# A change to a kernel

A Trainium2 kernel in raw Bass. Each change is traced through the code before it is run; then its result is given, and at the end why.

## The inputs

From the reference program:

~~~python
kernel_name = 'mk_sandwich_d1_jaxref_r4_69f4ca'
~~~

The reference program's inputs, by name, type and shape:

~~~text
L0_attn_x: float32 [32, 512, 256]
L0_attn_Wq: float32 [256, 256]
L0_attn_bq: float32 [256]
L0_attn_Wk: float32 [256, 64]
L0_attn_bk: float32 [64]
L0_attn_Wv: float32 [256, 64]
L0_attn_bv: float32 [64]
L0_attn_Wo: float32 [256, 256]
L0_attn_bo: float32 [256]
L0_ffn_gate_w: float32 [256, 16]
L0_ffn_gate_b: float32 [16]
L0_ffn_shared_wg: float32 [256, 128]
L0_ffn_shared_wu: float32 [256, 128]
L0_ffn_shared_wd: float32 [128, 256]
L0_ffn_experts_wg: float32 [16, 256, 128]
L0_ffn_experts_wu: float32 [16, 256, 128]
L0_ffn_experts_wd: float32 [16, 128, 256]
~~~

## The kernel

This version passes the check below. Parts that the changes do not touch are left out, as marked.

~~~python
from contextlib import ExitStack
import numpy as np
import concourse.bass as bass
from concourse import mybir
F32 = mybir.dt.float32
BF16 = mybir.dt.bfloat16
I32 = mybir.dt.int32
U32 = mybir.dt.uint32
ALU = mybir.AluOpType
ACT = mybir.ActivationFunctionType
AX_X = mybir.AxisListType.X
P = 128
B, T, D = 32, 512, 256
NT = T // P
NC = D // P
H, G, DH = 16, 4, 16
HG = H // G
E, I = 16, 128
# ... lines 19 to 27 left out
SPLIT_AT = EARLY_FINALS = 20
TILES = [(n * T * 2 + E * (P - 1)) // P for n in (SPLIT_AT, B - SPLIT_AT)]
ALL_TILES = sum(TILES)
STRIDE = max(SPLIT_AT, B - SPLIT_AT) * T + P
LIST = E * STRIDE + P
# ... lines 33 to 40 stand in the diff
RSQRT_SEED = float(0x5F3759DF)
MAX_UNITS = [(0, 0, 4, 128, 128), (1, 0, 4, 256, 256), (2, 0, 2, 384, 512), (2, 2, 2, 384, 512),
             (3, 0, 2, 512, 512), (3, 2, 2, 512, 512)]
EXP_UNITS = [(0, h, 1) for h in range(HG)] + [(1, h, 1) for h in range(HG)] + [(2, 0, 2), (2, 2, 2), (3, 0, 4)]
# ... lines 45 to 71 left out
SIDE = {
# ... lines 73 to 105 left out
    "plan_limits": (1, 6),
# ... lines 107 to 120 left out
    order = []
# ... lines 122 to 150 left out
def count_of(steps):
    numbers = {}
    for c in TURNS:
        for _, step, arg, ahead in TURN:
# ... lines 155 to 160 left out
def first_of_tail(steps, numbers):
    return min(numbers[step, arg, c + ahead] for c in (B, B + 1) for _, step, arg, ahead in TURN
               if step in steps and has(step, c + ahead))
D_TAIL = first_of_tail(FOR_DVE, D_NO)
# ... lines 165 to 171 stand in the diff
TAIL_TILES = {(B, 0): [7, 8, 9, 10], (B, 1): list(range(11)), (B, 2): list(range(11)), (B, 3): list(range(11)),
              (B + 1, 0): list(range(11)), (B + 1, 1): list(range(5))}
def tail_tiles():
    slots = [(c, (g, e)) for (c, g), es in TAIL_TILES.items() for e in es]
    return {slot: t for t, slot in enumerate(slots)}
TILE_IN = tail_tiles()
class Pause:
    def __init__(self, eng, cell, zeros=None, done=None):
        self.eng, self.cell, self.zeros, self.done = eng, cell[:, 0:1], zeros, done
    def __call__(self, number=None, later=False):
        if self.done is None:
            self.eng.memset(self.cell, 0.0)
            return
        if later:
            self.eng.wait_ge(self.done, number)
        self.eng.tensor_tensor(self.cell, self.zeros, self.zeros, ALU.add).then_inc(self.done, 1)
class Steps:
    def __init__(self, eng, sem, per):
        self.eng, self.sem, self.per = eng, sem, per
    def begin(self, n):
        self.base, self.c = self.per * n, 0
    def did(self, ins):
        ins.then_inc(self.sem, 1)
        self.c += 1
    def settle(self):
        self.eng.wait_ge(self.sem, self.base + self.c)
# ... lines 198 to 208 left out
def rsqrt_refine(dve, steps, out, work):
    for _ in range(3):
# ... lines 211 to 214 left out
        steps.did(dve.scalar_tensor_tensor(out=out, in0=work[0], scalar=1.5, in1=out, op0=ALU.add, op1=ALU.mult))
# ... lines 216 to 219 left out
def layer(nc, a, out):
    ctx = ExitStack()
    with ctx:
        def sb(name, shape, dt=F32):
            return ctx.enter_context(nc.sbuf_tensor(name, shape, dt))
        def sem(name):
            return ctx.enter_context(nc.semaphore(name))
# ... lines 227 to 231 left out
        sorted_dram = [dram(f"sorted_dram{k}", [LIST, ROW]) for k in range(2)]
        y_dram = dram("y_dram", [2 * TOKENS + ALL_TILES * P, D])
# ... lines 234 to 237 left out
        rope = sb("rope", [P, 4, T])
# ... lines 239 to 242 left out
        wgu = sb("wgu", [P, E + 1, NC, 2 * I])
# ... lines 244 to 248 left out
        before = sb("before", [P, P], BF16)
        ones_bf = sb("ones_bf", [P, P], BF16)
        iota_e = sb("iota_e", [P, E])
# ... lines 252 to 259 stand in the diff
        weights_in = sem("weights_in")
        consts = sem("consts")
        experts_in = sem("experts_in")
# ... lines 263 to 269 stand in the diff
def programs(nc, a, out, v):
    (q_stack_dram, k_stack_dram, h2_dram, sorted_dram) = (
        v[n] for n in ("q_stack_dram", "k_stack_dram", "h2_dram", "sorted_dram"))
    (wq, wkv, bq, bk, rope, wo, bo, gate_w, act_bias, wgu, wd) = (
        v[n] for n in ("wq", "wkv", "bq", "bk", "rope", "wo", "bo", "gate_w", "act_bias", "wgu", "wd"))
    (ident, ident_bf, mask_max, mask_exp, before, ones_bf, iota_e, token) = (
# ... lines 276 to 283 stand in the diff
    with ctx:
        def sb(name, shape, dt=F32):
            return ctx.enter_context(nc.sbuf_tensor(name, shape, dt))
        def psum(name, shape):
            return ctx.enter_context(nc.psum_tensor(name, shape, F32))
        def sem(name):
            return v["keep"].enter_context(nc.semaphore(name))
# ... lines 291 to 316 left out
        h2 = sb("h2", [P, 2, NT, ROW])
# ... lines 318 to 326 left out
        top_at = sb("top_at", [P, NT, 8], U32)
        expert = sb("expert", [P, NT, 2])
# ... lines 329 to 333 left out
        slot = [sb(f"slot{k}", [P, NT, 2], U32) for k in range(2)]
        routed_pos = sb("routed_pos", [P, NT, 2])
        tile_ends, tiles_of, jumps, spare = (sb(n, [P, E]) for n in ("tile_ends", "tiles_of", "jumps", "spare"))
        tiles_i = sb("tiles_i", [P, E], I32)
        past, jumped = sb("past", [P, TQ, E]), sb("jumped", [P, TQ, E])
# ... lines 339 to 371 left out
        plan_steps, planned = sem("plan_steps"), sem("planned")
# ... lines 373 to 376 left out
    block = v["keep"].enter_context(nc.Block())
    @block.sync
    def _(sp):
        tile_turn, rest_of_experts = sync_experts(sp)
        loads = [(wq[:, :, :, :].rearrange("p c o n -> p c (o n)"), a["wq"].rearrange("(c p) n -> p c n", p=P)),
                 (wkv[:, :, :], a["wkv"].rearrange("(c p) n -> p c n", p=P)),
                 (bq[:, :], a["bq"]), (bk[:, :], a["bk"]), (rope[:, :, :], a["rope"])]
# ... lines 384 to 388 left out
        for dst, src in loads:
            sp.dma_start(dst, src).then_inc(weights_in, 16)
        assert len(loads) == N_LOADS
        def load_expert(e):
            if e >= 1:
                sp.wait_ge(doubled, e + 1)
            gate, up, down = (a["eg"][e], a["eu"][e], a["ed"][e]) if e < E else (a["sg"], a["su"], a["sd"])
            sp.dma_start(wgu[:, e, :, 0:I], gate.rearrange("(c p) n -> p c n", p=P)).then_inc(experts_in, 16)
            sp.dma_start(wgu[:, e, :, I:], up.rearrange("(c p) n -> p c n", p=P)).then_inc(experts_in, 16)
            sp.dma_start(wd[:, e, :], down).then_inc(experts_in, 16)
        def store_parts(b, unit):
# ... lines 400 to 404 left out
            for part in range(PARTS):
                if unit < 2:
                    half = slice(unit * DH // 2, (unit + 1) * DH // 2)
                    dst = q_stack_dram[b % 2, Q_BLOCKS[part], half].rearrange("k d h t -> (d h) k t")
# ... lines 409 to 414 left out
                sp.dma_start(dst, src.unsqueeze(1).to_broadcast([src.shape[0], copies, T])) \
# ... lines 416 to 442 left out
        for c in TURNS:
            for at, step, arg, ahead in TURN:
# ... lines 445 to 460 left out
                if at == SIDE["store_q1"] and exists(c + 2):
                    store_parts(c + 2, 1)
                if at == SIDE["store_k"] and exists(c + 2):
# ... lines 464 to 474 stand in the diff
    def _(pool):
        prepare_experts, tile_turn, rest_of_experts = gpsimd_experts(pool)
        pause = Pause(pool, pool_cell, zero_col[0:1, 0:1], paused)
        pool.memset(ident[:, :], 0.0).then_inc(consts, 1)
        pool.memset(ident_bf[:, :], 0.0).then_inc(consts, 1)
        pool.memset(mask_max[:, :], 0.0).then_inc(consts, 1)
        pool.memset(mask_exp[:, :], 0.0).then_inc(consts, 1)
        pool.memset(before[:, :], 0.0).then_inc(consts, 1)
        pool.memset(ones_bf[:, :], 1.0).then_inc(consts, 1)
        pool.memset(zero_col[:, :], 0.0).then_inc(consts, 1)
        pool.memset(counts[:, NT, :], 0.0).then_inc(consts, 1)
        pool.memset(zero_heads[:, :, :], 0.0).then_inc(consts, 1)
        pool.memset(eps[:, :], EPS).then_inc(consts, 1)
        pool.memset(minus_half[:, :], -0.5).then_inc(consts, 1)
        pool.wait_ge(consts, 11)
        for m in (ident, ident_bf):
            pool.affine_select(out=m[:, :], in_=m[:, :], compare_op=ALU.not_equal, fill=1.0, base=0,
                               pattern=[[-1, P]], channel_multiplier=1).then_inc(consts, 1)
        pool.affine_select(out=mask_max[:, :], in_=mask_max[:, :], compare_op=ALU.is_ge, fill=MASKED,
                           base=0, pattern=[[-1, P]], channel_multiplier=1).then_inc(consts, 1)
        pool.affine_select(out=mask_exp[:, :], in_=mask_exp[:, :], compare_op=ALU.is_ge, fill=MASKED,
                           base=0, pattern=[[1, P]], channel_multiplier=-1).then_inc(consts, 1)
        pool.affine_select(out=before[:, :], in_=before[:, :], compare_op=ALU.is_ge, fill=1.0,
                           base=0, pattern=[[-1, P]], channel_multiplier=1).then_inc(consts, 1)
# ... lines 499 to 506 stand in the diff
        pool.iota(token[:, :], pattern=[[P, NT]], base=0, channel_multiplier=1,
                  allow_small_or_imprecise_dtypes=True).then_inc(consts, 1)
        def split(b, unit, stage):
# ... lines 510 to 521 left out
            if stage:
                k = stage - 1
                steps.did(pool.tensor_tensor(parts[k], r, zero_col[0:n, :].to_broadcast([n, T]), ALU.add))
                steps.settle()
                steps.did(pool.tensor_tensor(parts[2] if k == 1 else r, r, parts[k], ALU.subtract))
            elif unit == 0:
                steps.did(pool.tensor_tensor(r, roped_q[:, 0, 0, :], roped_q[:, 1, 1, :], ALU.subtract))
# ... lines 529 to 532 left out
        def split_max(b, pair):
# ... lines 534 to 545 left out
            steps.did(pool.tensor_tensor(negmax_rest[:, :, :], src, parts[0], ALU.subtract))
# ... lines 547 to 549 left out
            steps.did(pool.tensor_tensor(parts[2], negmax_rest[:, :, :], parts[1], ALU.subtract))
            steps.end()
        def root(kind, b, used):
# ... lines 553 to 572 left out
                root_steps_of.settle()
                pool.tensor_tensor(h2_std[:, b, :], var[:, :], out, ALU.mult)
                pool.tensor_tensor(h2_mean[:, b, :], moments[:, kind, :, 0], zero_heads[:, 0, 0:NT], ALU.add)
            root_steps_of.did(pool.tensor_tensor(guess[:, :], moments[:, kind, :, 0], out, ALU.mult))
# ... lines 577 to 590 stand in the diff
                pause(b, b >= 1)
            for k in range(2):
                pool.indirect_dma_start(
                    out=sorted_dram[b // SPLIT_AT][:, :], in_=h2[:, k, j, :], in_offset=None,
                    out_offset=bass.IndirectOffsetOnAxis(ap=slot[b % 2][:, j, k:k + 1], axis=0),
                ).then_inc(scattered[b % 2], 16)
        def divide(b, g):
# ... lines 598 to 601 left out
            pool.tensor_tensor(heads[:, :, g % 2 * DH:(g % 2 + 1) * DH], by_token[:, :, 0:DH],
                               inverse[:, :].unsqueeze(2).to_broadcast([P, T // 32, DH]), ALU.mult) \
                .then_inc(heads_ready, 1)
        root_steps_of = Steps(pool, root_steps, 0)
        root_steps_of.base = root_steps_of.c = 0
        for c in TURNS:
            for at, step, arg, ahead in TURN:
# ... lines 609 to 613 left out
                if step != "side":
                    continue
                if exists(c - 2):
# ... lines 617 to 624 stand in the diff
                    if at == SIDE["root_proj"]:
                        root(LN_PROJ, c - 1, proj_normed)
                    if at == SIDE["root_2"]:
# ... lines 628 to 630 left out
                if exists(c + 2) and c + 2 > 0:
# ... lines 632 to 636 left out
                            split(c + 2, 1, stage)
                    for stage in range(3):
                        if at == SIDE["split2" + "abc"[stage]]:
# ... lines 640 to 646 stand in the diff
    def _(pe):
        tile_turn, rest_of_experts = tensor_experts(pe)
        pe.wait_ge(consts, N_CONSTS)
# ... lines 650 to 691 left out
        def for_dve(step, arg, b):
# ... lines 693 to 696 left out
            if step in ("qe", "kk"):
                if step == "qe" and arg == 0:
                    if b == 0:
                        pe.wait_ge(weights_in, 16 * N_LOADS)
# ... lines 701 to 717 left out
            elif step == "pl":
                part = PLAN_AT.index(b)
                pe.wait_ge(planned, part + 1)
                for w in ((0, 1), (2,))[arg]:
                    for q in range(TQ):
                        at = (w % 2 * TQ + q) * P
                        ins = pe.transpose(ps[:, at:at + P], tile_plan[:, part, w, q:q + 1].to_broadcast([P, P]),
                                           ident[:, :])
            ins.then_inc(d_full, 1)
        def for_act(step, arg, b):
# ... lines 728 to 739 left out
            elif step == "rg":
                pe.wait_ge(doubled, 1)
# ... lines 742 to 760 left out
        for c in TURNS:
            for at, step, arg, ahead in TURN:
                b = c + ahead
                if step == "side" and (c, at) in TILE_IN:
                    tile_turn(TILE_IN[c, at])
# ... lines 766 to 771 left out
                elif step == "P":
                    weigh(b, *arg)
                elif step in FOR_DVE:
# ... lines 775 to 781 stand in the diff
    def _(act):
        tile_turn, rest_of_experts = scalar_experts(act)
        def double_weights(e):
            act.wait_ge(experts_in, 16 * 3 * (e + 1))
            act.activation(wgu[:, e], wgu[:, e], ACT.Copy, scale=2.0).then_inc(doubled, 1)
# ... lines 787 to 824 left out
        def take_v_t(b):
            number = D_NO["kk", 0, b]
            if b == 0:
                act.wait_ge(weights_in, 16 * N_LOADS)
# ... lines 829 to 831 left out
        def normalise(kind, dst, src, b, part, done):
# ... lines 833 to 837 left out
            if part:
                ins.then_inc(done, 1)
        for c in TURNS:
            for at, step, arg, ahead in TURN:
                b = c + ahead
                if step == "side":
                    if c == -3 and at == (3, 10):
                        act.wait_ge(weights_in, 16 * N_LOADS)
                        act.activation(gate_w[:, :, :], gate_w[:, :, :], ACT.Copy, scale=2.0).then_inc(doubled, 1)
# ... lines 847 to 859 left out
                    if (c, at) in TILE_IN:
                        tile_turn(TILE_IN[c, at])
                elif not exists(b):
                    continue
                elif step == "E":
                    exp(b, *arg)
                elif step in FOR_ACT:
# ... lines 867 to 873 stand in the diff
    def _(dve):
        take_plan, split_rows, tile_turn, rest_of_experts = vector_experts(dve)
        pause = Pause(dve, dve_cell)
        dve.memset(ks[KR:P, :, :, :], 1.0).then_inc(stack_ones, 1)
        dve.wait_ge(consts, N_CONSTS)
# ... lines 879 to 899 left out
        def reduce_max(b, g, u):
# ... lines 901 to 907 left out
            dve.tensor_reduce(negmax[:, g // 2, j, at:at + nh], src, AX_X, ALU.max, negate=True) \
                .then_inc(d_taken, 1)
        def take(step, arg, b):
# ... lines 911 to 913 left out
            if step == "qe":
                if arg == 0 and b == 0:
                    dve.wait_ge(weights_in, 16 * N_LOADS)
                if arg == 0 and b >= 1:
                    dve.wait_ge(split_steps, SPLITS * (3 * b - 2) + 1)
                dve.scalar_tensor_tensor(out=roped_q[:, arg, :, :], in0=ps.unsqueeze(1).to_broadcast([P, 2, T]),
                                         scalar=bq[:, arg:arg + 1], in1=rope[:, 0:2, :],
                                         op0=ALU.add, op1=ALU.mult).then_inc(d_taken, 1)
            elif step == "kk":
# ... lines 923 to 925 left out
                for dst, src, k in ((roped_k[:, 0, :], both, 2), (roped_k[even, 1, :], odd, 3)):
                    dve.scalar_tensor_tensor(out=dst, in0=ps[src, :], scalar=bk[src, :], in1=rope[src, k, :],
                                             op0=ALU.add, op1=ALU.mult)
                dve.wait_ge(v_t_ready, b + 1)
                dve.scalar_tensor_tensor(out=roped_k[odd, 1, :], in0=ps[even, :], scalar=bk[even, :],
                                         in1=rope[even, 3, :], op0=ALU.add, op1=ALU.mult).then_inc(d_taken, 1)
            elif step == "op":
                dve.tensor_tensor(proj[:, 2 * arg:2 * arg + 2, :], ps.rearrange("p (j n) -> p j n", j=2),
                                  bo[:, :].unsqueeze(1).to_broadcast([P, 2, D]), ALU.add) \
# ... lines 935 to 963 left out
        def name_choice(b):
# ... lines 965 to 970 left out
            route.did(dve.tensor_copy(expert[:, :, :], top_at[:, :, 0:2]))
            route.did(dve.reciprocal(top_sum[:, :], top_sum[:, :]))
        def weigh_choice(b):
            route.settle()
            for k in range(2):
                route.did(dve.tensor_tensor(h2[:, k, :, D + 1], top[:, :, k], top_sum[:, :], ALU.mult))
                route.did(dve.tensor_scalar(h2[:, k, :, D].bitcast(I32), token[:, :], 2.0, float(k),
                                           ALU.mult, ALU.add))
            for k in range(2):
                route.did(dve.tensor_tensor(onehot[:, :, k, :], iota_e[:, :].unsqueeze(1).to_broadcast([P, NT, E]),
                                           expert[:, :, k].unsqueeze(2).to_broadcast([P, NT, E]),
# ... lines 982 to 985 left out
        def first_split(unit):
# ... lines 987 to 989 left out
            first = Steps(dve, split_steps, 3 * SPLITS)
            first.begin(0)
            first.c = SPLITS * unit
            first.settle()
            if unit == 0:
                dve.wait_ge(d_taken, D_NO["qe", 1, 0] + 1)
                first.did(dve.tensor_tensor(r, roped_q[:, 0, 0, :], roped_q[:, 1, 1, :], ALU.subtract))
            elif unit == 1:
                first.did(dve.tensor_tensor(r, roped_q[:, 0, 1, :], roped_q[:, 1, 0, :], ALU.add))
            else:
                dve.wait_ge(d_taken, D_NO["kk", 0, 0] + 1)
                first.did(dve.tensor_tensor(r, roped_k[:, 0, :], roped_k[:, 1, :], ALU.add))
            for k in range(2):
                first.settle()
                first.did(dve.tensor_copy(parts[k], r))
                first.settle()
                first.did(dve.tensor_tensor(parts[2] if k == 1 else r, r, parts[k], ALU.subtract))
        def count(ps, number, b):
            if b not in (0, SPLIT_AT):
                route.did(dve.tensor_copy(counts[:, 0, :], counts[:, NT, :]))
            else:
                route.did(dve.memset(counts[:, 0, :], 0.0))
            for j in range(NT):
                route.settle()
                route.did(dve.tensor_tensor(counts[:, j + 1, :], counts[:, j, :],
                                           ps[:, (NT + j) * E:(NT + j + 1) * E], ALU.add))
            route.settle()
            dve.tensor_tensor(place[:, :, :], ps[:, 0:NT * E].rearrange("p (j e) -> p j e", j=NT),
                              counts[:, 0:NT, :], ALU.add).then_inc(d_taken, 1)
# ... lines 1019 to 1024 left out
            route.did(dve.tensor_reduce(routed_pos[:, :, :], placed[:, :, :, :], AX_X, ALU.add))
# ... lines 1026 to 1028 left out
            route.did(dve.tensor_scalar(token[:, :], token[:, :], float(T), None, ALU.add))
            route.settle()
            dve.scalar_tensor_tensor(out=slot[b % 2][:, :, :], in0=expert[:, :, :], scalar=float(STRIDE),
# ... lines 1032 to 1034 left out
        plan = Steps(dve, plan_steps, PLAN_STEPS)
        def do(ins):
            plan.did(ins)
            plan.settle()
        def plan_ends(half):
            plan.begin(half)
            do(dve.tensor_scalar(tiles_i[:, :], counts[:, NT, :], float(P - 1), None, ALU.add))
            do(dve.tensor_scalar(tiles_i[:, :], tiles_i[:, :], 7, None, ALU.arith_shift_right))
            do(dve.tensor_copy(tiles_of[:, :], tiles_i[:, :]))
            src, dst = tiles_of, jumps
            for k in (1, 2, 4, 8):
# ... lines 1046 to 1078 stand in the diff
                b = c + ahead
                if step == "side":
                    if c - 2 in (SPLIT_AT - 1, B - 1):
                        if at == SIDE["plan_ends"]:
                            plan_ends((c - 2) // SPLIT_AT)
                        if at == SIDE["plan_tiles"]:
                            plan_tiles((c - 2) // SPLIT_AT)
                        if at == SIDE["plan_limits"]:
                            plan_limits((c - 2) // SPLIT_AT)
# ... lines 1088 to 1120 left out
                    if (c, at) in TILE_IN:
                        tile_turn(TILE_IN[c, at])
# ... lines 1123 to 1130 left out
                elif step in FOR_DVE:
                    take(step, arg, b)
                    if b == 0 and step == "qe" and arg == 1:
                        first_split(0)
# ... lines 1135 to 1147 stand in the diff
    with ctx:
        def sb(name, shape, dt=F32):
            return ctx.enter_context(nc.sbuf_tensor(name, shape, dt))
        def psum(name, shape):
            return ctx.enter_context(nc.psum_tensor(name, shape, F32))
        def sem(name):
            return v["keep"].enter_context(nc.semaphore(name))
        wgu, wd, ident, zero_col, row_no = (v[n] for n in ("wgu", "wd", "ident", "zero_col", "row_no"))
        h2_std, h2_mean, tile_plan = v["h2_std"], v["h2_mean"], v["tile_plan"]
# ... lines 1157 to 1163 stand in the diff
        rows = sb("rows", [P, RD, ROW])
        rows_t = sb("rows_t", [P, 2, NC, P])
        gate = sb("gate", [P, 2, P])
# ... lines 1167 to 1187 left out
        numbered, kept = sem("numbered"), sem("kept")
# ... lines 1189 to 1209 left out
    def part_of_tile(t):
        return (0, t) if t < TILES[0] else (1, t - TILES[0])
# ... lines 1212 to 1226 left out
    def sync_experts(sp):
        def load_rows(t):
# ... lines 1229 to 1231 left out
                sp.wait_ge(d_taken, D_NO["pl", 0, PLAN_AT[0]] + 1)
            if t == TILES[0]:
                sp.wait_ge(d_taken, D_NO["pl", 0, PLAN_AT[1]] + 1)
# ... lines 1235 to 1242 stand in the diff
                sp.wait_ge(named, t - RD + 1)
            sp.dma_start(rows[:, k, :], sorted_dram[part][bass.ds(at, P), :]).then_inc(rows_loaded[k], 16)
        def load_h2(b):
            if b == 0:
# ... lines 1247 to 1249 left out
                sp.wait_ge(v["gates_exped"], B)
                sp.wait_ge(v["ln_ready"][2], B)
                sp.wait_ge(v["headst_ready"], 2 * B)
# ... lines 1253 to 1259 stand in the diff
                sp.wait_ge(x1_back, b - NH + 1)
            sp.dma_start(h2_in[:, b % NH], h2_dram[b].rearrange("(j p) d -> p j d", p=P)) \
                .then_inc(h2_loaded[b % NH], 16)
        def load_y(b):
            if b == 0 or b == SPLIT_AT:
                for k in range(YD):
                    sp.wait_ge(y_stored[k], 16 * stores_of(TILES[0] if b == 0 else ALL_TILES, k))
# ... lines 1267 to 1274 left out
        def turn(t):
            if t == 0:
                for n in range(AHEAD):
                    load_rows(n)
            if t + AHEAD < ALL_TILES:
                load_rows(t + AHEAD)
            if H2_FROM <= t < H2_FROM + 3 * NH and (t - H2_FROM) % 3 == 0:
                load_h2((t - H2_FROM) // 3)
            if Y_FROM <= t < Y_FROM + NY:
                load_y(t - Y_FROM)
            for b, i in final_steps(t):
                if i == 0:
                    if b >= 3:
                        store(b - 3)
                        load_h2(b - 2 + NH - 1)
                if i == 1 and b + NY < EARLY_FINALS:
                    load_y(b + NY)
# ... lines 1292 to 1302 left out
        return turn, rest
    def gpsimd_experts(pool):
        pause = Pause(pool, v["pool_cell"][:, 1:2], zero_col[0:1, 0:1], paused)
        def prepare():
            front_is_free(pool)
            pool.iota(own_row[:, :, :], pattern=[[TILES[0] * P, 2], [P, TQ * P]], base=2 * TOKENS, channel_multiplier=1,
                      allow_small_or_imprecise_dtypes=True).then_inc(numbered, 1)
        def store_y(t):
            k = t % YD
            pool.wait_ge(named, t + 1)
            pool.wait_ge(y_taken, t + 1)
            pause(t, t >= 1)
            pool.indirect_dma_start(
# ... lines 1316 to 1328 stand in the diff
                pool.wait_ge(finished, b - NS + 1)
            pool.tensor_tensor(summed[:, b % NS], y_in[:, b % NY, :, 0, :], y_in[:, b % NY, :, 1, :], ALU.add) \
                .then_inc(pair_added, 1)
        def root(b):
# ... lines 1333 to 1358 left out
            steps.end()
            pool.tensor_tensor(shift[:, b % 2, :], h2_mean[:, b, :], var[:, :], ALU.subtract) \
                .then_inc(norm_ready, 1)
# ... lines 1362 to 1376 stand in the diff
                    root(b - 2)
                if b < B:
                    add_pair(b)
        return prepare, turn, rest
    def tensor_experts(pe):
        expert = {}
# ... lines 1383 to 1387 left out
                ins = pe.transpose(ps_t[:, c * P:(c + 1) * P], rows[:, t % RD, c * P:(c + 1) * P], ident[:, :])
            ins.then_inc(turned, 1)
        def name_expert(t):
# ... lines 1391 to 1397 stand in the diff
                pe.wait_ge(hid_ready, t - 1)
            for c in range(NC):
                ins = pe.matmul(ps_gu[t % 2][:, 0:2 * I], rows_t[:, t % 2, c, :], wgu[:, expert[t], c, :],
# ... lines 1401 to 1407 left out
        def down(t):
# ... lines 1409 to 1411 left out
            pe.matmul(ps_y[t % 2][:, 0:D], hid_t[:, t % 2, :], wd[:, expert[t], :], start=True, stop=True) \
                .then_inc(y_done, 1)
        def s_turn(b):
# ... lines 1415 to 1420 left out
            elif b == EARLY_FINALS:
                pe.wait_ge(turned_out, ALL_TILES)
                pe.wait_ge(hid_t_ready, ALL_TILES)
# ... lines 1424 to 1430 left out
        def s_gates(b):
            pe.wait_ge(s_turned_out, NC * (b + 1))
            if b == EARLY_FINALS:
                pe.wait_ge(hid_ready, ALL_TILES)
            elif b > EARLY_FINALS:
                pe.wait_ge(s_gated, b)
            for c in range(NC):
                ins = pe.matmul(bank_g(b)[:, :], wgu[:, E, c, 0:I], h2t[:, b % 2, c, :],
                                start=(c == 0), stop=(c == NC - 1))
            ins.then_inc(s_gate_done, 1)
        def s_ups(b):
            if b >= 1:
                pe.wait_ge(s_hid_ready, b)
            for c in range(NC):
                ins = pe.matmul(bank_u(b)[:, :], wgu[:, E, c, I:2 * I], h2t[:, b % 2, c, :],
                                start=(c == 0), stop=(c == NC - 1))
            ins.then_inc(s_up_done, 1)
        def s_down(b):
# ... lines 1449 to 1451 left out
            elif b == EARLY_FINALS + 1:
                pe.wait_ge(y_taken, ALL_TILES)
# ... lines 1454 to 1459 left out
        def turn(t):
            if t == 0:
                pe.wait_ge(v["doubled"], E + 2)
                pe.wait_ge(v["experts_in"], 16 * 3 * (E + 1))
                pe.wait_ge(d_taken, D_TAIL)
                pe.wait_ge(a_taken, A_TAIL)
# ... lines 1466 to 1472 stand in the diff
            if t < ALL_TILES:
# ... lines 1474 to 1480 stand in the diff
                    s_turn(b)
                if i == 1:
                    s_gates(b)
                    s_ups(b)
                if i == 2:
                    s_down(b)
# ... lines 1487 to 1497 left out
        return turn, rest
    def scalar_experts(act):
# ... lines 1500 to 1532 left out
                                     bias=shift[:, b % 2, j:j + 1], scale=h2_std[:, b, j:j + 1])
            ins.then_inc(x1_back, 1)
        def turn(t):
# ... lines 1536 to 1542 stand in the diff
            if t < ALL_TILES:
                silu(t)
            for b, i in final_steps(t):
                if i == 0:
                    s_take_turned(b)
                if i == 1:
                    s_silu(b)
                if i == 2 and b >= 1:
                    bring_x1_back(b - 1)
# ... lines 1552 to 1562 left out
        return turn, rest
    def vector_experts(dve):
        pause = Pause(dve, v["dve_cell"][:, 1:2])
        def take_plan(ps, arg, part):
            if arg == 0:
                if part == 0:
                    front_is_free(dve)
# ... lines 1570 to 1583 stand in the diff
                dve.wait_ge(hid_turned, t - 1)
            dve.tensor_tensor(hid[:, t % 2, :], ps_gu[t % 2][:, I:2 * I], gate[:, t % 2, :], ALU.mult) \
                .then_inc(hid_ready, 1)
        def name_rows(t):
# ... lines 1588 to 1592 left out
            dve.tensor_tensor(kept_row[:, k:k + 1], rows[:, t % RD, D:D + 1].bitcast(I32),
                              keep[:, part, n:n + 1], ALU.bitwise_and).then_inc(masked, 1)
            dve.wait_ge(masked, t + 1)
            dve.tensor_tensor(to_row[k][:, :], kept_row[:, k:k + 1], aside[:, part, n:n + 1], ALU.bitwise_or) \
# ... lines 1597 to 1610 left out
        def add_shared(b):
            dve.wait_ge(s_done, b + 1)
            dve.wait_ge(pair_added, b + 1)
            for i in range(2):
                halves = slice(2 * i, 2 * i + 2)
                ps = bank_y(b, i)[:, :].rearrange("p (j d) -> p j d", j=2)
                ins = dve.tensor_tensor(summed[:, b % NS, halves], ps, summed[:, b % NS, halves], ALU.add)
# ... lines 1618 to 1630 left out
        def finish(b):
# ... lines 1632 to 1634 left out
            for j in range(NT):
                ins = dve.scalar_tensor_tensor(out=final[:, b % 2, j, :], in0=summed[:, b % NS, j, :],
                                               scalar=rstd[:, b % 2, j:j + 1], in1=x1[:, b % 2, j, :],
                                               op0=ALU.mult, op1=ALU.add)
            ins.then_inc(finished, 1)
# ... lines 1640 to 1646 stand in the diff
                if i == 0 and b >= 2:
                    finish(b - 2)
                if i == 1:
                    s_multiply(b)
                if i == 2:
                    add_shared(b)
                    gather(b)
# ... lines 1654 to 1661 left out
        return take_plan, split_rows, turn, rest
    return sync_experts, gpsimd_experts, tensor_experts, scalar_experts, vector_experts
def kernel(**inputs):
# ... lines 1665 to 1678 left out
    rope = np.stack([cos[nth[:P]] * scale, sin[nth[:P]] * scale, np.tile(cos[k_nth], (2, 1)),
# ... lines 1680 to 1682 left out
    act_bias[:, 1] = np.tile(np.pad(f("ffn_gate_b"), (0, E)), NT)
# ... lines 1684 to 1686 left out
    arrays = {
        "x": f("attn_x"), "wq": f("attn_Wq")[:, q_cols], "wkv": np.concatenate([f("attn_Wk")[:, k_cols], f("attn_Wv")], 1),
        "bq": f("attn_bq")[q_cols].reshape(2, P).T, "bk": np.tile(f("attn_bk")[k_cols], 2).reshape(P, 1),
        "rope": rope, "act_bias": act_bias, "wo": f("attn_Wo")[wo_rows], "bo": f("attn_bo"),
        "gate_w": np.pad(f("ffn_gate_w"), ((0, 0), (0, E))), "eg": f("ffn_experts_wg"), "eu": f("ffn_experts_wu"),
# ... lines 1692 to 1695 left out
    for k in arrays:
        arrays[k] = np.ascontiguousarray(arrays[k])
        ins[k] = nc.dram_tensor(f"in_{k}", arrays[k].shape, F32, kind="ExternalInput").ap()
# ... lines 1699 to 1702 left out
~~~

## The check

Each version is built for the chip and then run in the instruction-level simulator with its race detector on. The run must end, and the outputs must be finite and agree with the reference within bounds. A version can fail by a data race, a semaphore race, a deadlock, NaN or inf, wrong values, a read of memory that it has not written, or a refusal by the build. The simulator fills memory that was never written with NaN and refuses most reads of bytes that still belong to an earlier tile. The race detector takes semaphore waits and drains, with what follows from them, as order. Queue order serves between TensorE's matmuls and transposes, except in the row-tile case below; on another engine it does not order a compute instruction's write after an earlier compute instruction's read, whatever the distance. It also counts as data races, when nothing orders them, two engines on one PSUM bank and 32-partition quadrant, reads included; two matmuls from different row tiles of one tiling mode into one bank and quadrant; and two Pool instructions in which different Q7 cores both read or both write the same 16 partitions, the cores being counted from each operand's start partition. A wait on an engine's compute instruction covers its earlier compute instructions. Most reads of SBUF or PSUM bytes last written under another tensor's name are refused, padding included.

## Change 1, to the kernel above

~~~diff
--- before.py
+++ after.py
@@ -33,8 +33,8 @@
 ROW = D + 2
 TQ = 2
 RD, YD = 8, 8
+NAMED = 4
 AHEAD = 5
-PAD_FROM, PAD_EVERY = 70, 6
 H2_FROM = 140
 Y_FROM = TILES[0] + 5
 NH, NY, NS = 6, 3, 3
@@ -165,7 +165,8 @@
 A_TAIL = first_of_tail(FOR_ACT, A_NO)
 SPLITS = 5
 PER_STORE = 16 * 3 * PARTS
-FINALS_FROM, FINALS_OVER = TILES[0] + 8, ALL_TILES - TILES[0] - 10
+LAST_TURN = ALL_TILES + 2 + 12
+FINALS_FROM, FINALS_OVER = TILES[0] + 8, LAST_TURN - TILES[0] - 9
 def final_steps(t):
     n = 3 * EARLY_FINALS
     return [divmod(s, 3) for s in range(n) if FINALS_FROM + s * FINALS_OVER // n == t]
@@ -252,8 +253,7 @@
         token = sb("token", [P, NT])
         h2_std, h2_mean = sb("h2_std", [P, B, NT]), sb("h2_mean", [P, B, NT])
         tile_no, row_no = sb("tile_no", [P, TQ, E]), sb("row_no", [P, 1])
-        pad_base, pad_at = sb("pad_base", [P, E]), sb("pad_at", [P, 2, E], U32)
-        pad_row = wgu[:, E].rearrange("p c n -> p (c n)")[:, 0:ROW]
+        first_rows = rope[:, :, :].rearrange("p k t -> p (k t)")[:, 0:ROW]
         counts = sb("counts", [P, NT + 1, E])
         pool_cell, dve_cell = sb("pool_cell", [1, 2]), sb("dve_cell", [1, 2])
         zero_col = sb("zero_col", [P, 1])
@@ -263,7 +263,7 @@
         h2_stored = sem("h2_stored")
         doubled = sem("doubled")
         scattered = [sem(f"scattered{k}") for k in range(2)]
-        padded, spare_stored = sem("padded"), sem("spare_stored")
+        lists_begun = sem("lists_begun")
         tile_plan = sb("tile_plan", [P, 2, 3, TQ])
         keep = ctx
         programs(nc, a, out, locals())
@@ -276,8 +276,7 @@
         v[n] for n in ("ident", "ident_bf", "mask_max", "mask_exp", "before", "ones_bf", "iota_e", "token"))
     (h2_std, h2_mean, counts, pool_cell, dve_cell, zero_col, tile_no, row_no) = (
         v[n] for n in ("h2_std", "h2_mean", "counts", "pool_cell", "dve_cell", "zero_col", "tile_no", "row_no"))
-    (pad_base, pad_at, pad_row, padded, spare_stored) = (
-        v[n] for n in ("pad_base", "pad_at", "pad_row", "padded", "spare_stored"))
+    first_rows, lists_begun = v["first_rows"], v["lists_begun"]
     (weights_in, experts_in, consts, h2_stored, doubled, scattered, tile_plan) = (
         v[n] for n in ("weights_in", "experts_in", "consts", "h2_stored", "doubled", "scattered", "tile_plan"))
     ctx = ExitStack()
@@ -464,11 +463,13 @@
                     store_parts(c + 2, 2)
                 if (c, at) in TILE_IN:
                     tile_turn(TILE_IN[c, at])
-            if c == E + 1:
-                sp.wait_ge(doubled, E + 2)
+            if c == 0:
+                sp.wait_ge(weights_in, 16 * N_LOADS)
                 for part in range(2):
-                    sp.dma_start(sorted_dram[part][E * STRIDE:LIST, :], pad_row).then_inc(spare_stored, 16)
-        for t in range(len(TILE_IN), ALL_TILES + 2):
+                    sp.dma_start(sorted_dram[part][0:E * STRIDE, :].rearrange("(e s) d -> s e d", e=E)[0:P],
+                                 first_rows.unsqueeze(1).to_broadcast([P, E, ROW])).then_inc(lists_begun, 16)
+                    sp.dma_start(sorted_dram[part][E * STRIDE:LIST, :], first_rows).then_inc(lists_begun, 16)
+        for t in range(len(TILE_IN), LAST_TURN):
             tile_turn(t)
         rest_of_experts()
     @block.gpsimd
@@ -499,8 +500,6 @@
         pool.iota(iota_e[:, :], pattern=[[1, E]], base=0, channel_multiplier=0,
                   allow_small_or_imprecise_dtypes=True).then_inc(consts, 1)
         pool.iota(tile_no[:, :, :], pattern=[[P, TQ], [0, E]], base=0, channel_multiplier=1,
-                  allow_small_or_imprecise_dtypes=True).then_inc(consts, 1)
-        pool.iota(pad_base[:, :], pattern=[[STRIDE, E]], base=0, channel_multiplier=1,
                   allow_small_or_imprecise_dtypes=True).then_inc(consts, 1)
         pool.iota(row_no[:, :], pattern=[[0, 1]], base=0, channel_multiplier=1,
                   allow_small_or_imprecise_dtypes=True).then_inc(consts, 1)
@@ -577,14 +576,9 @@
             root_steps_of.settle()
             pool.tensor_scalar(shift[:, kind, :], guess[:, :], -1.0, None, ALU.mult).then_inc(ln_ready[kind], 1)
             pool.wait_ge(ln_ready[kind], b + 1)
-        def pad(e):
-            if e == 0:
-                pool.wait_ge(planned, 1)
-                pool.wait_ge(spare_stored, 16 * 2)
-            pool.indirect_dma_start(
-                out=sorted_dram[0][:, :], in_=pad_row, in_offset=None,
-                out_offset=bass.IndirectOffsetOnAxis(ap=pad_at[:, 0, e:e + 1], axis=0)).then_inc(padded, 16)
         def scatter(b, j):
+            if b == 0 and j == 0:
+                pool.wait_ge(lists_begun, 16 * 4)
             if j == 0:
                 pool.wait_ge(slots_ready, b + 1)
                 pool.wait_ge(h2_copied, 16 * (b + 1))
@@ -617,8 +611,6 @@
                     for j in range(NT):
                         if at == SIDE[f"scatter{j}"]:
                             scatter(c - 2, j)
-                if SPLIT_AT + 2 <= c < SPLIT_AT + 10 and at in ((0, 2), (2, 0)):
-                    pad(2 * (c - SPLIT_AT - 2) + at[0] // 2)
                 if (c, at) == (B - 1, (2, 5)):
                     prepare_experts()
                 if exists(c - 1):
@@ -640,7 +632,7 @@
                             split(c + 2, 2, stage)
                 if (c, at) in TILE_IN:
                     tile_turn(TILE_IN[c, at])
-        for t in range(len(TILE_IN), ALL_TILES + 2):
+        for t in range(len(TILE_IN), LAST_TURN):
             tile_turn(t)
         rest_of_experts()
     @block.tensor
@@ -775,7 +767,7 @@
                     for_dve(step, arg, b)
                 elif step in FOR_ACT:
                     for_act(step, arg, b)
-        for t in range(len(TILE_IN), ALL_TILES + 2):
+        for t in range(len(TILE_IN), LAST_TURN):
             tile_turn(t)
         rest_of_experts()
     @block.scalar
@@ -867,7 +859,7 @@
                     take(step, arg, b)
                 elif step == "kk":
                     take_v_t(b)
-        for t in range(len(TILE_IN), ALL_TILES + 2):
+        for t in range(len(TILE_IN), LAST_TURN):
             tile_turn(t)
         rest_of_experts()
     @block.vector
@@ -1046,33 +1038,42 @@
                 plan.did(dve.tensor_copy(dst[:, 0:k], src[:, 0:k]))
                 do(dve.tensor_tensor(dst[:, k:E], src[:, k:E], src[:, 0:E - k], ALU.add))
                 src, dst = dst, tile_ends if dst is jumps else jumps
-            do(dve.tensor_tensor(pad_at[:, half, :], counts[:, NT, :], pad_base[:, :], ALU.add))
             do(dve.tensor_tensor(spare[:, :], tile_ends[:, :], tiles_of[:, :], ALU.subtract))
             do(dve.scalar_tensor_tensor(out=spare[:, :], in0=spare[:, :], scalar=float(P),
                                         in1=counts[:, NT, :], op0=ALU.mult, op1=ALU.add))
         def plan_tiles(half):
+            expert_of, first, valid, real, moved = (tile_plan[:, half, 0, :], tile_plan[:, half, 1, :], tile_plan[:, half, 2, :],
+                                                    jumped[:, :, 0], jumped[:, :, 1])
             do(dve.tensor_tensor(past[:, :, :], tile_no[:, :, :],
                                  tile_ends[:, :].unsqueeze(1).to_broadcast([P, TQ, E]), ALU.is_ge))
-            do(dve.tensor_reduce(tile_plan[:, half, 0, :], past[:, :, 0:E - 1], AX_X, ALU.add))
-            do(dve.tensor_scalar(jumps[:, :], tiles_of[:, :], -float(P), float(STRIDE), ALU.mult, ALU.add))
-            do(dve.tensor_tensor(jumped[:, :, :], past[:, :, :],
-                                 jumps[:, :].unsqueeze(1).to_broadcast([P, TQ, E]), ALU.mult))
-            do(dve.tensor_reduce(tile_plan[:, half, 1, :], jumped[:, :, 0:E - 1], AX_X, ALU.add))
-            do(dve.scalar_tensor_tensor(out=tile_plan[:, half, 1, :], in0=tile_no[:, :, 0], scalar=float(P),
-                                        in1=tile_plan[:, half, 1, :], op0=ALU.mult, op1=ALU.add))
-            do(dve.tensor_scalar(jumped[:, :, 0], past[:, :, E - 1], -1.0, 1.0, ALU.mult, ALU.add))
-            do(dve.tensor_tensor(tile_plan[:, half, 1, :], tile_plan[:, half, 1, :], jumped[:, :, 0], ALU.mult))
-            do(dve.scalar_tensor_tensor(out=tile_plan[:, half, 1, :], in0=past[:, :, E - 1], scalar=float(E * STRIDE),
-                                        in1=tile_plan[:, half, 1, :], op0=ALU.mult, op1=ALU.add))
-        def plan_limits(half):
+            do(dve.tensor_reduce(expert_of, past[:, :, 0:E - 1], AX_X, ALU.add))
             do(dve.tensor_tensor(jumps[:, 0:E - 1], spare[:, 1:E], spare[:, 0:E - 1], ALU.subtract))
             do(dve.tensor_tensor(jumped[:, :, 0:E - 1], past[:, :, 0:E - 1],
                                  jumps[:, 0:E - 1].unsqueeze(1).to_broadcast([P, TQ, E - 1]), ALU.mult))
-            do(dve.tensor_reduce(tile_plan[:, half, 2, :], jumped[:, :, 0:E - 1], AX_X, ALU.add))
-            do(dve.scalar_tensor_tensor(out=tile_plan[:, half, 2, :], in0=tile_no[:, :, 0], scalar=-float(P),
-                                        in1=tile_plan[:, half, 2, :], op0=ALU.mult, op1=ALU.add))
-            dve.tensor_scalar(tile_plan[:, half, 2, :], tile_plan[:, half, 2, :], spare[:, 0:1], None, ALU.add) \
-                .then_inc(planned, 1)
+            do(dve.tensor_reduce(valid, jumped[:, :, 0:E - 1], AX_X, ALU.add))
+            do(dve.scalar_tensor_tensor(out=valid, in0=tile_no[:, :, 0], scalar=-float(P), in1=valid,
+                                        op0=ALU.mult, op1=ALU.add))
+            do(dve.tensor_scalar(valid, valid, spare[:, 0:1], None, ALU.add))
+            do(dve.tensor_scalar(jumps[:, :], tiles_of[:, :], float(P), None, ALU.mult))
+            do(dve.tensor_tensor(jumped[:, :, :], past[:, :, :],
+                                 jumps[:, :].unsqueeze(1).to_broadcast([P, TQ, E]), ALU.mult))
+        def plan_limits(half):
+            expert_of, first, valid, real, moved = (tile_plan[:, half, 0, :], tile_plan[:, half, 1, :], tile_plan[:, half, 2, :],
+                                                    jumped[:, :, 0], jumped[:, :, 1])
+            do(dve.tensor_reduce(first, jumped[:, :, 0:E - 1], AX_X, ALU.add))
+            do(dve.scalar_tensor_tensor(out=first, in0=tile_no[:, :, 0], scalar=float(P), in1=first,
+                                        op0=ALU.mult, op1=ALU.subtract))
+            do(dve.tensor_scalar(real, past[:, :, E - 1], -1.0, 1.0, ALU.mult, ALU.add))
+            do(dve.scalar_tensor_tensor(out=moved, in0=valid, scalar=float(P), in1=first, op0=ALU.is_lt, op1=ALU.mult))
+            do(dve.tensor_scalar(moved, moved, 0.0, -float(P), ALU.is_gt, ALU.mult))
+            do(dve.tensor_tensor(valid, valid, moved, ALU.add))
+            do(dve.tensor_scalar(moved, valid, 0.0, None, ALU.min))
+            do(dve.tensor_tensor(first, first, moved, ALU.add))
+            do(dve.scalar_tensor_tensor(out=first, in0=expert_of, scalar=float(STRIDE), in1=first,
+                                        op0=ALU.mult, op1=ALU.add))
+            do(dve.tensor_tensor(first, first, real, ALU.mult))
+            dve.scalar_tensor_tensor(out=first, in0=past[:, :, E - 1], scalar=float(E * STRIDE), in1=first,
+                                     op0=ALU.mult, op1=ALU.add).then_inc(planned, 1)
             plan.end()
         for c in TURNS:
             for at, step, arg, ahead in TURN:
@@ -1135,13 +1136,13 @@
                     if b == 0 and step == "kk":
                         first_split(1)
                         first_split(2)
-        for t in range(len(TILE_IN), ALL_TILES + 2):
+        for t in range(len(TILE_IN), LAST_TURN):
             tile_turn(t)
         rest_of_experts()
-PLAN_STEPS = 3 + 8 + 3 + 9 + 4
+PLAN_STEPS = 3 + 8 + 2 + 9 + 9 + 1
 ROUTE_STEPS = (1 + NT + NT + 1 + 2 + 4 + 2
                + 1 + NT + 2 + 1 + 1)
-N_CONSTS = 21
+N_CONSTS = 20
 N_LOADS = 9
 def expert_phases(nc, a, out, v):
     ctx = ExitStack()
@@ -1157,7 +1158,7 @@
         sorted_dram, y_dram, h2_dram = (v[n] for n in ("sorted_dram", "y_dram", "h2_dram"))
         plan_row = sb("plan_row", [1, 2, 2, TQ * P], I32)
         limits = sb("limits", [P, TQ * P])
-        below = sb("below", [P, TQ * P])
+        within = sb("within", [P, 2, TQ * P])
         keep = sb("keep", [P, 2, TQ * P], I32)
         aside = sb("aside", [P, 2, TQ * P], I32)
         own_row = sb("own_row", [P, 2, TQ * P])
@@ -1235,8 +1236,6 @@
             if n == 0:
                 for i in range(2):
                     sp.wait_ge(v["scattered"][i], 16 * 2 * NT * (SPLIT_AT, B)[part] // 2)
-                sp.wait_ge(v["padded"], 16 * (part + 1) * E)
-                sp.wait_ge(v["spare_stored"], 16 * 2)
             at = sp.value_load(plan_row[0:1, part, 1, n:n + 1], min_val=0, max_val=LIST - P)
             if t >= RD:
                 sp.wait_ge(y_taken, t - RD + 1)
@@ -1253,7 +1252,7 @@
                 sp.wait_ge(weighed, len(P_NO))
                 sp.wait_ge(d_taken, len(D_NO))
                 sp.wait_ge(a_taken, len(A_NO))
-                sp.wait_ge(kept, 6)
+                sp.wait_ge(kept, 10)
                 for i in range(2):
                     sp.wait_ge(v["scattered"][i], 16 * 2 * NT * B // 2)
             if b >= NH:
@@ -1316,13 +1315,6 @@
                 out=y_dram[:, :], in_=ysb[:, k, :], in_offset=None,
                 out_offset=bass.IndirectOffsetOnAxis(ap=to_row[k][:, 0:1].bitcast(U32), axis=0),
             ).then_inc(y_stored[k], 16)
-        def pad(e):
-            if e == 0:
-                pool.wait_ge(v["planned"], 2)
-            pool.indirect_dma_start(
-                out=sorted_dram[1][:, :], in_=v["pad_row"], in_offset=None,
-                out_offset=bass.IndirectOffsetOnAxis(ap=v["pad_at"][:, 1, e:e + 1], axis=0),
-            ).then_inc(v["padded"], 16)
         def add_pair(b):
             pool.wait_ge(y_loaded[b % NY], 16 * (b // NY + 1))
             if b >= NS:
@@ -1362,15 +1354,12 @@
         def turn(t):
             if 3 <= t < ALL_TILES + 3:
                 store_y(t - 3)
-            if t >= PAD_FROM and t < PAD_FROM + PAD_EVERY * E and (t - PAD_FROM) % PAD_EVERY == 0:
-                pad((t - PAD_FROM) // PAD_EVERY)
             for b, i in final_steps(t):
                 if i == 0:
                     add_pair(b)
                 if i == 1 and b >= 1:
                     root(b - 1)
         def rest():
-            turn(ALL_TILES + 2)
             root(EARLY_FINALS - 1)
             for b in range(EARLY_FINALS, B + 2):
                 if b - 2 >= EARLY_FINALS:
@@ -1391,7 +1380,11 @@
             part, n = part_of_tile(t)
             if n == 0:
                 pe.wait_ge(d_taken, D_NO["pl", 0, PLAN_AT[part]] + 1)
-            expert[t] = pe.value_load(plan_row[0:1, part, 0, n:n + 1], min_val=0, max_val=E - 1)
+            if n % NAMED == 0:
+                many = min(NAMED, TILES[part] - n)
+                _, named_now = nc.values_load_multi_w_load_instructions(
+                    plan_row[0:1, part, 0, n:n + many], engines=(mybir.EngineType.PE,), min_val=0, max_val=E - 1)
+                expert.update(zip(range(t, t + many), named_now))
         def gate_up(t):
             pe.wait_ge(turned_out, t + 1)
             if t >= 2:
@@ -1466,7 +1459,7 @@
                 pe.wait_ge(sums_taken, G * B)
                 turn_rows(0)
                 name_expert(0)
-            if t >= 2:
+            if 2 <= t < ALL_TILES + 2:
                 turn_hidden(t - 2)
             if t + 1 < ALL_TILES:
                 turn_rows(t + 1)
@@ -1474,7 +1467,7 @@
                 gate_up(t)
             if t + 1 < ALL_TILES:
                 name_expert(t + 1)
-            if t >= 2:
+            if 2 <= t < ALL_TILES + 2:
                 down(t - 2)
             for b, i in final_steps(t):
                 if i == 0:
@@ -1536,7 +1529,7 @@
             if t == 0:
                 front_is_free(act)
                 take_turned(0)
-            if t >= 2:
+            if 2 <= t < ALL_TILES + 2:
                 take_hidden(t - 2)
             if t + 1 < ALL_TILES:
                 take_turned(t + 1)
@@ -1570,14 +1563,20 @@
                 return dve.tensor_copy(plan_row[0:1, part, :, :], ps[0:1, :].rearrange("p (w n) -> p w n", w=2))
             return dve.tensor_copy(limits[:, :], ps[:, 0:TQ * P])
         def split_rows(part):
-            done = 3 * part
+            done = 5 * part
             dve.wait_ge(d_taken, D_NO["pl", 1, PLAN_AT[part]] + 1)
-            dve.tensor_scalar(keep[:, part, :], limits[:, :], row_no[:, 0:1], -1.0, ALU.is_gt, ALU.mult).then_inc(kept, 1)
-            dve.tensor_scalar(below[:, :], limits[:, :], row_no[:, 0:1], None, ALU.is_le).then_inc(kept, 1)
+            dve.tensor_scalar(within[:, 0, :], limits[:, :], row_no[:, 0:1], -1.0, ALU.is_gt, ALU.mult).then_inc(kept, 1)
+            dve.tensor_scalar(within[:, 1, :], limits[:, :], row_no[:, 0:1], 0.0, ALU.add, ALU.is_ge).then_inc(kept, 1)
             dve.wait_ge(kept, done + 2)
+            dve.scalar_tensor_tensor(out=within[:, 1, :], in0=limits[:, :], scalar=0.0, in1=within[:, 1, :],
+                                     op0=ALU.is_lt, op1=ALU.mult).then_inc(kept, 1)
+            dve.wait_ge(kept, done + 3)
+            dve.tensor_tensor(keep[:, part, :], within[:, 0, :], within[:, 1, :], ALU.subtract).then_inc(kept, 1)
+            dve.wait_ge(kept, done + 4)
             dve.wait_ge(numbered, 1)
-            dve.tensor_tensor(aside[:, part, :], below[:, :], own_row[:, part, :], ALU.mult).then_inc(kept, 1)
-            dve.wait_ge(kept, done + 3)
+            dve.scalar_tensor_tensor(out=aside[:, part, :], in0=keep[:, part, :], scalar=1.0, in1=own_row[:, part, :],
+                                     op0=ALU.add, op1=ALU.mult).then_inc(kept, 1)
+            dve.wait_ge(kept, done + 5)
         def multiply(t):
             dve.wait_ge(gated, t + 1)
             if t >= 2:
@@ -1640,7 +1639,7 @@
         def turn(t):
             if t < ALL_TILES:
                 multiply(t)
-            if t >= 2:
+            if 2 <= t < ALL_TILES + 2:
                 name_rows(t - 2)
                 take_y(t - 2)
             for b, i in final_steps(t):
~~~

### Trace

1. Hunks in order.
- Constants: `NAMED = 4` added, `PAD_FROM`/`PAD_EVERY` dropped.
- `LAST_TURN = ALL_TILES + 14`; `FINALS_OVER` is now derived from it.
- `pad_base`, `pad_at`, `pad_row` removed; `first_rows` is a view of `rope`, columns 0:258. `padded` and `spare_stored` are replaced by `lists_begun`.
- SP: at `c == 0`, four DMAs fill the first 128 rows of each expert list and the spare block; the tile loop runs to `LAST_TURN`.
- Pool: the `pad_base` iota and `pad` go; `scatter(0, 0)` waits `lists_begun` ≥ 64.
- PE, ACT, DVE loops run to `LAST_TURN`.
- DVE `plan_ends` loses a step; `plan_tiles` and `plan_limits` are rewritten; `PLAN_STEPS` changes, `N_CONSTS = 20`.
- `below` becomes `within`; `load_rows` loses two waits; `kept` goes from 6 to 10.
- Pool second `pad` and `turn(ALL_TILES + 2)` removed.
- PE loads four expert numbers at once; `2 <= t < ALL_TILES + 2` guards on three engines.
- `split_rows` has five steps.

2. Sizes. TILES[0] = (20480 + 2032) // 128 = 175, TILES[1] = (12288 + 2032) // 128 = 111, ALL_TILES = 286, LAST_TURN = 300, STRIDE = 10368. FINALS_FROM = 183, FINALS_OVER = 300 − 175 − 9 = 116. The last final step, s = 59, lands at 183 + 6844 // 60 = 297, inside `range(…, 300)`. Before: 183 + 59·101 // 60 = 282.

3. `consts`. 11 memsets, 5 `affine_select`, and iotas `iota_e`, `tile_no`, `row_no`, `token`: 20. `N_CONSTS = 20` is met exactly.

4. Plan steps. `plan_ends`: 3 + 8 + 2 = 13. `plan_tiles`: `past`, `expert_of`, `jumps`, `jumped`, `valid` three times, `jumps`, `jumped` = 9. `plan_limits`: ten `do` calls, then the `planned` instruction. The sum is 32, and `3 + 8 + 2 + 9 + 9 + 1` = 32. The old code had 14 + 9 + 4 = 27 `do` steps with the same `plan.end()`, so `end` adds none to the count. Each step settles before the next; `real` and `moved` overwrite `jumped` only after the reduce into `first` settled.

5. Plan arithmetic. `spare[e]` = start_e·128 + count_e. `valid` = spare[expert] − 128·tile, the rows left for this tile. `first` = 128·tile − 128·start_e, the local offset. `moved` = −128 when valid < 128 and first > 0. Example count 300: local tiles 0, 1 have valid 300, 172, first 0, 128. Tile 2 has valid 44, first 256; valid becomes −84, first becomes 172, so rows 172..299 are read, all scattered. Count 50: first = 0, valid 50, rows 0..127 read, rows 50..127 hold the fill. Count 256: tile 1 has valid 128, not moved. Tiles past the end: `real` = 0, first = E·STRIDE, the filled spare block; valid ≤ 0 is lowered to ≤ −128 when first > 0.

6. `split_rows`. `within0` = −(limit > row). `within1` = (limit < 0)·(limit + row ≥ 0). `keep` = within0 − within1. Limit −84: rows 84..127 get −1, list rows 256..299, the 44 new ones; rows 0..83 go aside, so no token row of `y_dram` is written twice. Limit ≤ −128: none kept. `aside` = (keep + 1)·own_row, values below 2·16384 + 175·128 + 255·128 + 127, exact in fp32. A spare tile with valid 0 and first 0 would give within0 = 0 and within1 = 0, also none kept. The masks agree with the plan.

7. `kept` waits. Part 0 counts 1..5, part 1 6..10, waits at done + 2, 3, 4, 5. Could part 1's write of `within[:, 0]` overtake part 0's read? `dve.wait_ge(kept, done + 5)` covers it. SP's wait for 10 is the total.

8. Fill DMAs. The source `rope` is written under its own name by the load, and `sp.wait_ge(weights_in, 16 * N_LOADS)` waits for all nine. `weights_in` has no further printed increments. DVE only reads `rope`. The destination `(e s) d -> s e d`, `[0:P]`, names each element once: 2048 runs of 1032 bytes over 16 engines, far below 65,535. The broadcast sits on the source's second dim; the Trainium skill, "DMA: Bandwidth & Descriptors", allows a repeated source. The scatter overwrites these rows only after `pool.wait_ge(lists_begun, 16 * 4)`, the full count. `scatter(0, 0)` runs at c = 2, the fill is issued at the end of c = 0, so no cycle shows. `load_rows` waits on `scattered`, which follows that wait.

9. Does `rope`'s space get reused while the fill reads it? `rope` is allocated in `layer`, and the fill has finished before the first scatter. No overlap appears.

10. Fill content. Rope values are finite. Column D read as I32 is and-masked with `keep` = 0. The outputs of those rows go to `own_row` rows.

11. Removed waits. SP lost `padded`, which followed `planned` through Pool. `load_rows` retains the waits on `d_taken` for `"pl", 0`, and PE's transposes wait `planned`. Reads stay below the count, covered by the `scattered` waits: 640 each for 10 batches, 1024 for 16. Pool lost `wait_ge(planned, …)`; it no longer reads a plan buffer.

12. Late turns. Pool: `store_y(t - 3)` for t up to 288 is now inside the loop, so `turn(288)` leaving `rest` keeps 286 stores. PE `turn_rows`, `gate_up`, `name_expert`, ACT `take_turned`, `silu`, DVE `multiply` carry upper guards. SP: `load_h2` over 140..155, `load_y` over 180..182. `store(b - 3)` and `load_h2(b + 3)` follow the final steps on every engine alike. The `rest` bodies of SP, PE, ACT and DVE are left out.

13. PSUM in late finals. With finals now running after the last tile, steps with b < 20 still take the early banks; `bank_g`, `bank_u`, `bank_y` are left out. The switch at b = 20 waits `turned_out`, `hid_t_ready`, `hid_ready`, `y_taken` ≥ 286, all met by then. `load_y(20)` waits for all `y_stored`; in-loop loads stop at b + 3 < 20. Spacing is 116/60 ≈ 1.9 turns, at most one step per turn, in unchanged order.

14. `name_expert`. t = 0 loads n 0..3; t = 172 has many = 3; t = 175 is part 1, n = 0, behind the `d_taken` wait; n = 108 has many = 3. Every tile gets a value before `gate_up`. `name_expert(t + 1)` precedes `down(t - 2)`, so about seven values are live against four before. The register budget and the multi-load's ordering are not printed, and the Trainium skill does not say.

15. Space. `within` adds 1 KiB, `pad_base` and `pad_at` free 192 bytes; the total cannot be formed.

16. Weighing. All counts match and the plan arithmetic holds on the cases run. The riskiest new access is the scatter over the prefilled rows of `sorted_dram`, closed by `pool.wait_ge(lists_begun, 16 * 4)`. Remaining risk lies with the multi-register load and the added space, both build matters. The forecast is a pass.

Verdict before the run: it passes the check (chance of passing: 77 in 100).

### Result

The version passed the check. It also gave the right result on a Trainium2 chip.

## Why change 1 passed

A near version failed with a data race:

~~~text
RaceCondition: Single-core race (core 0)
WRITE(y_dram) without proper synchronization with prior op WRITE(y_dram) that updates y_stored4 to 112, but this WRITE only waited on y_stored4 >= 96. Both are SDMA packets (numbered per (queue, engine) ring, over the whole run, in the order their producers registered them): prior is packet #308 on SWDGE queue 0 (qPoolDynamic) engine 9; current is packet #309 on SWDGE queue 0 (qPoolDynamic) engine 0: different SDMA engines of one queue, and nothing but a waited semaphore orders packets across engines. Remedy: wait the earlier DMA's semaphore before issuing the later one, or keep every packet o [cut]
[cut]
~~~

From that version to this one (the hunks that bear on the fault; 4 others are left out):

~~~diff
--- before.py
+++ after.py
@@ -1065,10 +1065,9 @@
                                         op0=ALU.mult, op1=ALU.subtract))
             do(dve.tensor_scalar(real, past[:, :, E - 1], -1.0, 1.0, ALU.mult, ALU.add))
-            do(dve.tensor_scalar(moved, valid, -1.0, float(P), ALU.mult, ALU.add))
-            do(dve.tensor_scalar(moved, moved, 0.0, None, ALU.max))
-            do(dve.tensor_tensor(moved, moved, first, ALU.min))
-            do(dve.tensor_tensor(moved, moved, real, ALU.mult))
-            plan.did(dve.tensor_tensor(valid, valid, moved, ALU.add))
-            do(dve.tensor_tensor(first, first, moved, ALU.subtract))
+            do(dve.scalar_tensor_tensor(out=moved, in0=valid, scalar=float(P), in1=first, op0=ALU.is_lt, op1=ALU.mult))
+            do(dve.tensor_scalar(moved, moved, 0.0, -float(P), ALU.is_gt, ALU.mult))
+            do(dve.tensor_tensor(valid, valid, moved, ALU.add))
+            do(dve.tensor_scalar(moved, valid, 0.0, None, ALU.min))
+            do(dve.tensor_tensor(first, first, moved, ALU.add))
             do(dve.scalar_tensor_tensor(out=first, in0=expert_of, scalar=float(STRIDE), in1=first,
                                         op0=ALU.mult, op1=ALU.add))
@@ -1565,12 +1564,18 @@
             return dve.tensor_copy(limits[:, :], ps[:, 0:TQ * P])
         def split_rows(part):
-            done = 3 * part
+            done = 5 * part
             dve.wait_ge(d_taken, D_NO["pl", 1, PLAN_AT[part]] + 1)
-            dve.tensor_scalar(keep[:, part, :], limits[:, :], row_no[:, 0:1], -1.0, ALU.is_gt, ALU.mult).then_inc(kept, 1)
-            dve.tensor_scalar(below[:, :], limits[:, :], row_no[:, 0:1], None, ALU.is_le).then_inc(kept, 1)
+            dve.tensor_scalar(within[:, 0, :], limits[:, :], row_no[:, 0:1], -1.0, ALU.is_gt, ALU.mult).then_inc(kept, 1)
+            dve.tensor_scalar(within[:, 1, :], limits[:, :], row_no[:, 0:1], 0.0, ALU.add, ALU.is_ge).then_inc(kept, 1)
             dve.wait_ge(kept, done + 2)
+            dve.scalar_tensor_tensor(out=within[:, 1, :], in0=limits[:, :], scalar=0.0, in1=within[:, 1, :],
+                                     op0=ALU.is_lt, op1=ALU.mult).then_inc(kept, 1)
+            dve.wait_ge(kept, done + 3)
+            dve.tensor_tensor(keep[:, part, :], within[:, 0, :], within[:, 1, :], ALU.subtract).then_inc(kept, 1)
+            dve.wait_ge(kept, done + 4)
             dve.wait_ge(numbered, 1)
-            dve.tensor_tensor(aside[:, part, :], below[:, :], own_row[:, part, :], ALU.mult).then_inc(kept, 1)
-            dve.wait_ge(kept, done + 3)
+            dve.scalar_tensor_tensor(out=aside[:, part, :], in0=keep[:, part, :], scalar=1.0, in1=own_row[:, part, :],
+                                     op0=ALU.add, op1=ALU.mult).then_inc(kept, 1)
+            dve.wait_ge(kept, done + 5)
         def multiply(t):
             dve.wait_ge(gated, t + 1)
~~~

The weakest place is the last, partly filled tile of an expert that has more than one tile. With no pad rows, that tile's read is moved back over rows that the previous tile already covers, so both tiles carry the same token numbers.

In the near version, `moved` is the smaller of 128 − valid and `first`, and `valid` grows by it. For a count of 300 the third tile gets `moved` = 84, `valid` = 128 and `first` = 172. The old mask (`is_gt` against `row_no`) keeps all 128 rows, so list rows 172..255 are stored twice to the same `y_dram` rows.

The message names two writes to `y_dram` on different engines of one SWDGE queue; their numbers, #308 and #309, are counted per ring. The only printed write to `y_dram` is the one in `store_y`, and at 16 per store `y_stored4` reaches 112 with the seventh store of slot 4, tile 52. Rows sent aside differ for every tile, so with the near mask only neighbouring tiles of one expert name the same rows. The rule comes from the message, which says of different SDMA engines of one queue that "nothing but a waited semaphore orders packets across engines", and the Trainium skill, "DMA: Bandwidth & Descriptors", agrees that the same queue does not order one DMA's write after another DMA's write.

This version encodes the move as a negative limit: `do(dve.tensor_tensor(valid, valid, moved, ALU.add))` gives −84. `within[:, 1, :]` is set only where the limit is negative and limit + row ≥ 0, so `keep` holds rows 84..127. `aside` sends rows 0..83 to `own_row`, which differs for every tile and partition. No `y_dram` row gets two writers, so no wait is needed.

The trace in hindsight. Steps 5 and 6 decided it: the count-300 case showed that "no token row of `y_dram` is written twice", which is the race the near version hit. Step 11 is false in "640 each for 10 batches, 1024 for 16": a batch issues 4 · 2 DMAs of 16, so the waits are 1280 and 2048. It is also false in "Reads stay below the count": an expert with fewer than 128 rows reads on into the fill, as step 5 says, and tiles past the end read the spare block. Step 4's "Each step settles before the next" does not hold for the four `plan.did` copies in `plan_ends`, which write other columns than the step after them. Step 13 puts the `y_taken` wait at b = 20; the printed one stands at `EARLY_FINALS + 1`, which is 21. Step 14's "about seven values are live" recounts: t − 2 to t + 4 just after a load of four. Steps 4, 12 and 13 rested on left-out lines (`plan.end()`, the `rest` bodies, the bank functions). Step 16 ranked the scatter over the prefilled rows as riskiest; the near run points to the `y_dram` stores. The pass settles the multi-register load, the added space and the late-final banks for these inputs.

To carry over. When a change lets two tiles read overlapping rows of a sorted list, run one partial-tile count by hand through the mask that forms the scatter indices and confirm that each destination row is named by one tile only. The writes of two indirect stores from one queue are not ordered without a wait or an explicit drain that covers the earlier store.
